# Staggering the refresh of the four gate accumulators in the recurrent loop, with shifted input blocks and new rules for instruction padding

A Trainium2 kernel in Tile, reviewed for correctness before it was run.

## The reference

~~~python
import numpy as np
import jax
import jax.numpy as jnp
def _softmax(x, axis=-1):
    return jax.nn.softmax(x, axis=axis)
def _gelu(x):
    return jax.nn.gelu(x, approximate=True)
def _silu(x):
    return jax.nn.silu(x)
def _sigmoid(x):
    return jax.nn.sigmoid(x)
def _layernorm(x, axis=-1, eps=1e-05):
    m = jnp.mean(x, axis=axis, keepdims=True)
    v = jnp.var(x, axis=axis, keepdims=True)
    return (x - m) / jnp.sqrt(v + eps)
def _scatter_add(tgt, idx, src, axis=0):
    return tgt.at[idx].add(src)
def _segment_sum(src, seg, n):
    return jax.ops.segment_sum(src, seg, n)
kernel_name = 'mk_cond_resid_d2_seqx_r4_da0455'
def setup_inputs(seed: int=0):
    np.random.seed(seed)
    _w = jnp.asarray
    def _rec_inputs():
        import jax
        import jax.numpy as jnp
        _rk = jax.random.key(seed)
        x = -0.000125 + 0.9999 * jax.random.normal(jax.random.fold_in(_rk, 1), (2, 1024, 256), jnp.float32)
        _lenS = 1024 - jax.random.randint(jax.random.fold_in(_rk, 7), (2,), 0, max(1, 1024 // 4) + 1, jnp.int32)
        _lenS2 = 1024 - jax.random.randint(jax.random.fold_in(_rk, 8), (2,), 0, max(1, 1024 // 4) + 1, jnp.int32)
        cond_1024 = -0.00493535 + 1.00056 * jax.random.normal(jax.random.fold_in(_rk, 11), (2, 256), jnp.float32)
        return (x, cond_1024)
    x, cond_1024 = _rec_inputs()
    def _L0_cond_setup():
        import jax, jax.numpy as jnp
        import numpy as np
        import math
        N, T, D, H = (64, 128, 256, 256)
        key = jax.random.key(seed)
        k1, k2, k3, k4 = jax.random.split(key, 4)
        x = jax.random.normal(k1, (N, T, D), dtype=jnp.float32)
        h0 = jax.random.normal(k2, (N, H), dtype=jnp.float32)
        Wx = jax.random.normal(k3, (D, 4 * H), dtype=jnp.float32) / math.sqrt(D)
        Wh = jax.random.normal(k4, (H, 4 * H), dtype=jnp.float32) / math.sqrt(H)
        b = jnp.zeros((4 * H,), dtype=jnp.float32)
        return {'x': x, 'h0': h0, 'Wx': Wx, 'Wh': Wh, 'b': b}
    _L0_cond_all = _L0_cond_setup()
    _L0_cond_in = {k: v for k, v in _L0_cond_all.items() if k in ('Wx', 'Wh', 'b')}
    del _L0_cond_all
    def _L1_cond_setup():
        import jax, jax.numpy as jnp
        import numpy as np
        D_MODEL = 256
        D_FF = 1024
        N_EXPERTS = 8
        TOP_K = 2
        N_SHARED = 2
        B, T = (4, 512)
        key = jax.random.key(seed)
        ks = jax.random.split(key, 9)
        Hs = D_FF // 2
        Hr = D_FF // 4
        inp = {'x': jax.random.normal(ks[0], (B, T, D_MODEL), dtype=jnp.float32), 't_emb': jax.random.normal(ks[1], (B, D_MODEL), dtype=jnp.float32), 'W_router': 0.01 * jax.random.normal(ks[2], (N_EXPERTS, 2 * D_MODEL), dtype=jnp.float32), 'router_bias': jnp.zeros((N_EXPERTS,), dtype=jnp.float32), 's_w1': 0.02 * jax.random.normal(ks[3], (N_SHARED, Hs, D_MODEL), dtype=jnp.float32), 's_w3': 0.02 * jax.random.normal(ks[4], (N_SHARED, Hs, D_MODEL), dtype=jnp.float32), 's_w2': 0.02 * jax.random.normal(ks[5], (N_SHARED, D_MODEL, Hs), dtype=jnp.float32), 'r_w1': 0.02 * jax.random.normal(ks[6], (N_EXPERTS, Hr, D_MODEL), dtype=jnp.float32), 'r_w2': 0.02 * jax.random.normal(ks[7], (N_EXPERTS, D_MODEL, Hr), dtype=jnp.float32)}
        return inp
    _L1_cond_all = _L1_cond_setup()
    _L1_cond_in = {k: v for k, v in _L1_cond_all.items() if k in ('W_router', 'router_bias', 's_w1', 's_w3', 's_w2', 'r_w1', 'r_w2')}
    del _L1_cond_all
    return {'x': x, 'cond_1024': cond_1024, 'L0_cond_Wx': _L0_cond_in['Wx'], 'L0_cond_Wh': _L0_cond_in['Wh'], 'L0_cond_b': _L0_cond_in['b'], 'L1_cond_W_router': _L1_cond_in['W_router'], 'L1_cond_router_bias': _L1_cond_in['router_bias'], 'L1_cond_s_w1': _L1_cond_in['s_w1'], 'L1_cond_s_w3': _L1_cond_in['s_w3'], 'L1_cond_s_w2': _L1_cond_in['s_w2'], 'L1_cond_r_w1': _L1_cond_in['r_w1'], 'L1_cond_r_w2': _L1_cond_in['r_w2']}
def reference(x, cond_1024, L0_cond_Wx, L0_cond_Wh, L0_cond_b, L1_cond_W_router, L1_cond_router_bias, L1_cond_s_w1, L1_cond_s_w3, L1_cond_s_w2, L1_cond_r_w1, L1_cond_r_w2):
    import jax
    import jax.numpy as jnp
    def _L0_cond_ref(x, h0, Wx, Wh, b):
        import jax, jax.numpy as jnp
        import numpy as np
        import math
        N, T, D, H = (64, 128, 256, 256)
        Hdim = h0.shape[1]
        c0 = jnp.zeros_like(h0)
        xW = jnp.einsum('ntd,dk->tnk', x, Wx) + b
        def step(carry, xw_t):
            prev_h, prev_c = carry
            a = xw_t + prev_h @ Wh
            i = jax.nn.sigmoid(a[:, :Hdim])
            f = jax.nn.sigmoid(a[:, Hdim:2 * Hdim])
            o = jax.nn.sigmoid(a[:, 2 * Hdim:3 * Hdim])
            g = jnp.tanh(a[:, 3 * Hdim:])
            next_c = f * prev_c + i * g
            next_h = o * jnp.tanh(next_c)
            return ((next_h, next_c), next_h)
        _, hs = jax.lax.scan(step, (h0, c0), xW)
        return jnp.transpose(hs, (1, 0, 2))
    def _L1_cond_ref(x, t_emb, W_router, router_bias, s_w1, s_w3, s_w2, r_w1, r_w2):
        import jax, jax.numpy as jnp
        import numpy as np
        D_MODEL = 256
        D_FF = 1024
        N_EXPERTS = 8
        TOP_K = 2
        N_SHARED = 2
        B, T = (4, 512)
        Bn, Tn, C = x.shape
        N = Bn * Tn
        x_flat = x.reshape(N, C)
        t_flat = jnp.broadcast_to(t_emb[:, None, :], (Bn, Tn, C)).reshape(N, C)
        shared_out = jnp.zeros_like(x_flat)
        for e in range(N_SHARED):
            h = jax.nn.silu(x_flat @ s_w1[e].T) * (x_flat @ s_w3[e].T)
            shared_out = shared_out + h @ s_w2[e].T
        shared_out = shared_out / N_SHARED
        router_in = jnp.concatenate([x_flat, t_flat], axis=-1)
        s = jax.nn.sigmoid((router_in @ W_router.T).astype(jnp.float32))
        sel_scores = s + router_bias
        _, topk_idx = jax.lax.top_k(sel_scores, TOP_K)
        s_sel = jnp.take_along_axis(s, topk_idx, axis=1)
        denom = jnp.sum(s_sel, axis=1, keepdims=True)
        gates = jnp.where(denom > 1e-09, s_sel / (denom + 1e-09), 1.0 / TOP_K).astype(x.dtype)
        gates_full = jnp.sum(jax.nn.one_hot(topk_idx, N_EXPERTS, dtype=x.dtype) * gates[..., None], axis=1)
        routed_out = jnp.zeros_like(x_flat)
        for e in range(N_EXPERTS):
            h = jax.nn.gelu(x_flat @ r_w1[e].T, approximate=False)
            routed_out = routed_out + h @ r_w2[e].T * gates_full[:, e:e + 1]
        out = (shared_out + routed_out) / (N_SHARED + TOP_K)
        return out.reshape(Bn, Tn, C)
    x = x + _L0_cond_ref(x, cond_1024, L0_cond_Wx, L0_cond_Wh, L0_cond_b)
    x = x + _L1_cond_ref(x, cond_1024, L1_cond_W_router, L1_cond_router_bias, L1_cond_s_w1, L1_cond_s_w3, L1_cond_s_w2, L1_cond_r_w1, L1_cond_r_w2)
    return x
_drawn_inputs = setup_inputs
def setup_inputs(seed=0):
    import zlib
    import numpy as np
    out = dict(_drawn_inputs(seed))
    spreads = {'L0_cond_b': (0.0, 0.1), 'L1_cond_router_bias': (0.0, 0.737)}
    factors = {'cond_1024': 8.0,
     'L1_cond_W_router': 8.0,
     'L1_cond_s_w1': 8.0,
     'L1_cond_s_w3': 8.0,
     'L1_cond_s_w2': 8.0,
     'L1_cond_r_w1': 5.933,
     'L1_cond_r_w2': 5.759}
    for name, (base, spread) in spreads.items():
        noise = np.random.default_rng([zlib.crc32(name.encode()), seed]).standard_normal(out[name].shape)
        drawn = base * np.exp(spread * noise) if base else spread * noise
        out[name] = jnp.asarray(drawn.astype(out[name].dtype))
    for name, factor in factors.items():
        out[name] = (out[name] * factor).astype(out[name].dtype)
    return out
~~~

## The kernel before

This version passed the check below.

~~~python
from collections import deque
from contextlib import ExitStack
import concourse.bass as bass
import concourse.tile as tile
from concourse import mybir
from concourse.masks import make_identity
from concourse._compat import with_exitstack
F32 = mybir.dt.float32
BF16 = mybir.dt.bfloat16
AF = mybir.ActivationFunctionType
ALU = mybir.AluOpType
AX = mybir.AxisListType
PSUM = bass.MemoryType.PSUM
P = 128
N = 2
T = 1024
D = 256
K = D // P
Q = 4
ROWS = P // Q
TB = ROWS // N
XB = 128
LOAD = 2
E = 8
HR = 256
NS = 2
HS = 512
TOP_K = 2
LAST = 32
GROUPS = [128] * 3 + [32] + [128] * 3 + [64] * 3 + [LAST]
PACES = [128] * 6 + [60, 60, 48, 27, 0]
FILL_BANKS = 2
ROOM = 4
ASIDE = 0.19
WARM = 5
FETCH = 256
EARLY = 12
STEP = 137
FROM, UPTO = 72, 140
WAITS = (
    0, 1, 12, 13, 14, 15, 15, 16, 17, 18, 19, 20, 21, 22, 23, 24, 25, 26, 27, 28, 29,
    30, 31, 31, 32, 33, 34, 35, 36, 37, 38, 39, 40, 41, 42, 43, 44, 45, 46, 47, 47,
    48, 49, 50, 51, 52, 53, 54, 55, 56, 57, 58, 59, 60, 61, 62, 63, 63, 64, 65, 66,
    67, 68, 69, 70, 71, 72, 73, 74, 75, 76, 77, 78, 79, 79, 80, 81, 82, 83, 84, 85,
    86, 87, 88, 89, 90, 91, 92, 93, 94, 95, 95, 96, 97, 98, 99, 100, 101, 102, 103,
    104, 105, 106, 107, 108, 109, 110, 111, 111, 112, 113, 114, 115, 116, 117, 118,
    119, 120, 121, 122, 123, 124, 125, 126, 127, 127, 128, 129, 130, 131, 132, 133,
    134, 135, 136, 137, 138, 139, 140, 141, 142, 143, 143, 144, 145, 146, 147, 148,
    149, 149, 150, 151, 152, 153, 154, 155, 156, 157, 157, 158, 159, 159, 160, 160,
    161, 162, 163, 164, 165, 165, 166, 167, 168, 169, 170, 171, 172, 173, 174, 175,
    175, 176, 177, 178, 179, 180, 181, 181, 182, 183, 184, 185, 185, 186, 187, 188,
    189, 189, 190, 191, 191, 192, 193, 193, 194, 195, 196, 197, 197, 198, 199, 200,
    201, 201, 202, 203, 204, 205, 206, 207, 207, 208, 209, 210, 211, 212, 213, 214,
    215, 216, 217, 218, 218, 219, 220, 221, 222, 223, 223, 224, 225, 226, 227, 228,
    229, 230, 231, 232, 233, 234, 235, 236, 237, 238, 239, 239, 240, 241, 242, 243,
    244, 245, 246, 247, 248, 249, 250, 251, 252, 253, 254, 255, 255, 256, 257, 258,
    259, 260, 261, 262, 263, 264, 265, 266, 267, 268, 269, 270, 271, 271, 272, 273,
    274, 275, 276, 277, 278, 279, 280, 281, 282, 283, 284, 285, 286, 287, 287, 288,
    289, 290, 291, 292, 293, 294, 295, 296, 297, 298, 299, 300, 301, 302, 303, 303,
    304, 305, 306, 307, 308, 309, 310, 311, 312, 313, 314, 315, 316, 317, 318, 319,
    319, 320, 321, 322, 323, 324, 325, 326, 327, 328, 329, 330, 331, 332, 333, 334,
    335, 335, 336, 337, 338, 339, 340, 341, 342, 343, 344, 345, 346, 347, 348, 349,
    350, 351, 351, 352, 353, 354, 355, 356, 357, 358, 359, 360, 361, 362, 363, 364,
    365, 366, 367, 367, 368, 369, 370, 371, 372, 373, 374, 375, 376, 377, 378, 379,
    380, 381, 382, 383, 383, 384, 385, 386, 387, 388, 389, 390, 391, 392, 393, 394,
    395, 396, 397, 398, 399, 399, 400, 401, 402, 403, 404, 405, 406, 407, 408, 409,
    410, 411, 412, 413, 414, 415, 415, 416, 417, 418, 419, 419, 420, 421, 421, 422,
    423, 423, 424, 425, 425, 427, 428, 430, 431, 431, 432, 433, 433, 434, 435, 435,
    436, 437, 437, 438, 439, 439, 440, 441, 444, 447, 447, 448, 449, 450, 451, 452,
    453, 454, 455, 456, 457, 460, 462, 463, 463, 464, 465, 466, 467, 468, 469, 470,
    471, 472, 473, 474, 475, 476, 479, 479, 480, 481, 482, 483, 484, 485, 486, 487,
    488, 489, 490, 491, 492, 493, 494, 495, 495, 496, 497, 498, 499, 500, 501, 502,
    503, 504, 505, 506, 507, 508, 509, 510, 511, 511, 512, 513, 514, 515, 516, 517,
    518, 519, 520, 521, 521, 522, 523, 526, 527, 527, 528, 529, 529, 530, 531, 532,
    533, 534, 535, 536, 537, 538, 539, 540, 541, 542, 543, 543, 544, 545, 546, 547,
    548, 549, 550, 551, 552, 553, 554, 555, 556, 557, 558, 559, 559, 560, 561, 562,
    563, 564, 565, 566, 567, 568, 569, 570, 571, 572, 573, 574, 575, 575, 576, 577,
    578, 579, 580, 581, 582, 583, 584, 585, 586, 587, 588, 589, 590, 591, 591, 592,
    593, 594, 595, 596, 597, 598, 599, 600, 601, 602, 603, 604, 605, 606, 607, 607,
    608, 609, 610, 611, 612, 613, 614, 615, 616, 617, 618, 619, 620, 621, 622, 623,
    623, 624, 625, 626, 627, 628, 629, 630, 631, 632, 633, 634, 635, 636, 637, 638,
    639, 639, 640, 641, 642, 643, 644, 645, 646, 647, 648, 649, 650, 651, 652, 653,
    654, 655, 655, 656, 657, 658, 659, 660, 661, 662, 663, 664, 665, 666, 667, 668,
    669, 670, 671, 671, 672, 673, 674, 675, 676, 677, 678, 679, 680, 681, 682, 683,
    684, 685, 686, 687, 687, 688, 689, 690, 691, 692, 693, 694, 695, 696, 697, 698,
    699, 700, 701, 702, 703, 703, 704, 705, 706, 707, 708, 709, 710, 711, 712, 713,
    714, 715, 716, 717, 718, 719, 719, 720, 721, 722, 723, 724, 725, 726, 727, 728,
    729, 730, 731, 732, 733, 734, 735, 735, 736, 737, 738, 739, 740, 741, 742, 743,
    744, 745, 746, 747, 748, 749, 750, 751, 751, 752, 753, 754, 755, 756, 757, 758,
    759, 760, 761, 762, 763, 764, 765, 766, 767, 767, 768, 769, 770, 771, 772, 773,
    774, 775, 776, 777, 778, 779, 780, 781, 782, 783, 783, 784, 785, 786, 787, 788,
    789, 790, 791, 792, 793, 794, 795, 796, 797, 798, 799, 799, 800, 801, 802, 803,
    804, 805, 805, 806, 807, 807, 808, 809, 810, 811, 812, 814, 815, 815, 816, 817,
    817, 818, 819, 819, 820, 821, 821, 822, 823, 823, 824, 825, 825, 826, 827, 828,
    830, 831, 831, 832, 833, 833, 834, 835, 835, 836, 837, 837, 838, 839, 840, 841,
    843, 845, 846, 847, 847, 848, 849, 850, 851, 852, 853, 854, 855, 856, 857, 858,
    859, 860, 861, 862, 862, 863, 863, 864, 865, 866, 867, 868, 869, 870, 871, 872,
    873, 874, 875, 878, 879, 879, 880, 881, 882, 883, 884, 885, 886, 887, 888, 889,
    891, 895, 895, 896, 897, 898, 899, 900, 901, 902, 903, 904, 905, 907, 910, 911,
    911, 912, 913, 914, 915, 916, 917, 918, 919, 920, 921, 922, 923, 924, 925, 926,
    927, 927, 928, 929, 930, 931, 932, 933, 934, 935, 936, 937, 938, 940, 943, 943,
    944, 945, 946, 947, 948, 949, 950, 951, 952, 953, 954, 956, 958, 959, 959, 960,
    961, 962, 963, 964, 965, 966, 967, 968, 970, 971, 972, 973, 974, 975, 975, 976,
    977, 978, 979, 980, 981, 982, 983, 984, 985, 986, 987, 988, 989, 990, 991, 991,
    992, 993, 994, 994, 997, 999, 1001, 1003, 1004, 1006, 1007, 1007, 1009, 1011,
    1017, 1019, 1020, 1021, 1022,
)
ISSUED = -188
OUT_SCALE = 1.0 / (NS + TOP_K)
RSQRT2 = 0.7071067811865476
BLOCKS = [
    (0, 0, 0), (0, 0, 1), (1, 0, 0), (1, 0, 1), (1, 1, 0), (0, 1, 0), (0, 1, 1), (1, 1, 1)
]
class Fill:
    def __init__(self):
        self.pe, self.act, self.dve = deque(), deque(), deque()
        self.aside = deque()
        self.last = False
        self.issued = ISSUED
        self.step = 0
        self.banks = FILL_BANKS
    def add(self, queue, cost, fn, lag):
        queue.append((self.step + lag, cost, fn))
    def to_act(self, cost, fn, lag=0):
        self.add(self.act, cost, fn, lag)
    def to_dve(self, cost, fn, lag=1, late=False):
        self.dve.append((self.step + lag, cost, fn, late))
    def run_dve(self, budget):
        while True:
            ready, cost, fn, late = self.dve[0] if self.dve else (0, 0.0, None, True)
            if fn and ready <= self.step and cost <= budget and not (late and self.aside):
                self.dve.popleft()
            elif self.aside and budget >= ASIDE:
                cost, fn = ASIDE, self.aside.popleft()
            else:
                return
            budget -= cost
            fn()
    def run(self, queue, budget):
        while queue and queue[0][0] <= self.step and queue[0][1] <= budget:
            _, cost, fn = queue.popleft()
            budget -= cost
            fn()
    def ready_pe(self, count, room):
        done, banks = 0, self.banks
        for opens, cost, _ in self.pe:
            if done == count or opens > banks or cost > room:
                break
            banks -= opens
            room -= cost
            done += 1
        return done
    def run_pe(self, count, room):
        done = 0
        while (
            done < count and self.pe
            and self.pe[0][0] <= self.banks and self.pe[0][1] <= room
        ):
            opens, cost, fn = self.pe.popleft()
            room -= cost
            self.banks -= opens
            fn()
            done += 1
        return done
    def let_go(self):
        self.banks += 1
@with_exitstack
def lstm_moe_kernel(
    ctx: ExitStack,
    tc: tile.TileContext,
    xT: bass.AP,
    condT: bass.AP,
    wx: bass.AP,
    wh: bass.AP,
    b: bass.AP,
    wrT: bass.AP,
    rbias: bass.AP,
    s_w1T: bass.AP,
    s_w3T: bass.AP,
    s_w2T: bass.AP,
    r_w1T: bass.AP,
    r_w2T: bass.AP,
    out: bass.AP,
):
    nc = tc.nc
    const = ctx.enter_context(tc.tile_pool(name="const", bufs=1))
    wx_sb = const.tile([P, K, 4 * D], F32, name="wx_sb")
    wh_sb = const.tile([P, K, 4 * D], F32, name="wh_sb")
    cond_sb = const.tile([P, K, N], F32, name="cond_sb")
    xT_sb = const.tile([P, K, T, N], F32, name="xT_sb")
    b_sb = const.tile([P, 4 * D // P], F32, name="b_sb")
    xT_v = xT.rearrange("(k p) t n -> p k t n", p=P)
    def load_x(t0, t1):
        for k in range(K):
            nc.sync.dma_start(out=xT_sb[:, k, t0:t1, :], in_=xT_v[:, k, t0:t1, :])
    for k in range(K):
        nc.scalar.dma_start(out=wx_sb[:, k, :], in_=wx[k * P : (k + 1) * P, :])
    load_x(0, TB)
    nc.sync.dma_start(out=b_sb, in_=b)
    nc.sync.dma_start(out=cond_sb, in_=condT.rearrange("(k p) n -> p k n", p=P))
    for k in range(K):
        nc.sync.dma_start(out=wh_sb[:, k, :], in_=wh[k * P : (k + 1) * P, :])
    load_x(TB, XB)
    wr_sb = const.tile([P, 2 * K, E], F32, name="wr_sb")
    rb_sb = const.tile([P, E], F32, name="rb_sb")
    w1_sb = const.tile([P, K, NS * HS], F32, name="w1_sb")
    w3_sb = const.tile([P, K, NS * HS], F32, name="w3_sb")
    w2_sb = const.tile([P, NS * HS // P, D], F32, name="w2_sb")
    r1_sb = const.tile([P, K, E * HR], F32, name="r1_sb")
    r2_sb = const.tile([P, E * HR // P, D], F32, name="r2_sb")
    rest = deque()
    def later(dst, src):
        rest.append((dst, src))
    def load_next():
        dst, src = rest.popleft()
        at = dst[0:1]
        while len(at.shape) > 2:
            at = at[:, 0]
        nc.vector.memset(at[:, 0:1], 0.0)
        nc.sync.dma_start(out=dst, in_=src)
    for k in range(K):
        later(xT_sb[:, k, XB : 2 * XB, :], xT_v[:, k, XB : 2 * XB, :])
    later(wr_sb, wrT.rearrange("(k p) e -> p k e", p=P))
    later(rb_sb, rbias.to_broadcast([P, E]))
    for k in range(K):
        for c in range(0, NS * HS, D):
            later(w1_sb[:, k, c : c + D], s_w1T[k * P : (k + 1) * P, c : c + D])
            later(w3_sb[:, k, c : c + D], s_w3T[k * P : (k + 1) * P, c : c + D])
    for k in range(K):
        for c in range(0, HR * E, D):
            later(r1_sb[:, k, c : c + D], r_w1T[k * P : (k + 1) * P, c : c + D])
    w2_v = s_w2T.rearrange("(c p) d -> p c d", p=P)
    r2_v = r_w2T.rearrange("(c p) d -> p c d", p=P)
    for c in range(NS * HS // P):
        later(w2_sb[:, c, :], w2_v[:, c, :])
    for c in range(E * HR // P):
        later(r2_sb[:, c, :], r2_v[:, c, :])
    for t0 in range(2 * XB, T, XB):
        for k in range(K):
            cols = slice(t0, t0 + XB)
            later(xT_sb[:, k, cols, :], xT_v[:, k, cols, :])
    SHARED = OUT_SCALE / NS
    ident = const.tile([P, P], F32, name="ident")
    make_identity(nc, ident)
    zero = const.tile([P, TB, K, N], F32, name="zero")
    nc.vector.memset(zero, 0.0)
    ident_s = const.tile([P, P], F32, name="ident_s")
    nc.vector.tensor_scalar(ident_s, ident, 1.0 / SHARED, None, ALU.mult)
    fold = const.tile([P, P // 2], F32, name="fold")
    nc.vector.tensor_add(fold, ident[:, : P // 2], ident[:, P // 2 :])
    rev = const.tile([P, E], F32, name="rev")
    nc.gpsimd.iota(
        rev,
        pattern=[[-1, E]],
        base=E,
        channel_multiplier=0,
        allow_small_or_imprecise_dtypes=True,
    )
    x2T = const.tile([P, K, T, N], F32, name="x2T")
    gates_ps = ctx.enter_context(tc.tile_pool(name="gates_ps", bufs=1, space=PSUM))
    fill_ps = ctx.enter_context(tc.tile_pool(name="fill_ps", bufs=FILL_BANKS, space=PSUM))
    cells_ps = ctx.enter_context(tc.tile_pool(name="cells_ps", bufs=1, space=PSUM))
    stepp = ctx.enter_context(tc.tile_pool(name="step", bufs=3))
    inputs = ctx.enter_context(tc.tile_pool(name="inputs", bufs=2))
    stepsp = ctx.enter_context(tc.tile_pool(name="steps", bufs=2))
    hidden = ctx.enter_context(tc.tile_pool(name="hidden", bufs=1))
    work = ctx.enter_context(tc.tile_pool(name="work", bufs=3))
    route = ctx.enter_context(tc.tile_pool(name="route", bufs=2))
    fill = Fill()
    def product(*operands, **how):
        fill.issued += 4
        nc.tensor.matmul(*operands, **how)
    def bank():
        if fill.last:
            pool, name = behind[0]
            behind.rotate(-1)
        else:
            pool, name = fill_ps, "ps_f"
        return pool.tile([P, 2, 256], F32, name=name)
    behind = deque([
        (gates_ps, "ps00"), (fill_ps, "ps_f"), (gates_ps, "ps01"),
        (gates_ps, "ps10"), (fill_ps, "ps_f"), (gates_ps, "ps11"),
    ])
    cond_lg = const.tile([P, E], F32, name="cond_lg")
    x2 = x2T.rearrange("p k t n -> p k (t n)")
    out_tn = out.rearrange("n t d -> t n d")
    def condition_scores(lg, k):
        product(
            lg, cond_b[:, k].rearrange("p s n -> p (s n)"), wr_sb[:, K + k, :],
            start=(k == 0), stop=(k == K - 1), skip_group_check=True,
        )
        if k == K - 1:
            fill.to_dve(0.25, lambda: keep_scores(lg))
    def keep_scores(lg):
        nc.vector.tensor_copy(cond_lg, lg)
        fill.let_go()
    def experts(t0, S):
        W = N * S
        NT = max(1, W // P)
        two = t0 + S == T
        PT = P if two else min(P, W)
        lag = 0 if two else 1
        mov = [x2[:, k, N * t0 : N * t0 + W] for k in range(K)]
        st = {}
        def lhs(k, i):
            return toks(mov[k], i)
        def toks(a, i):
            return a[:, i * P : i * P + min(P, W)]
        def scores(i):
            if i == 0:
                st["lg"] = bank()[:PT, :, :E]
            for r in range(0, PT, W):
                for k in range(K):
                    product(
                        st["lg"][r : min(r + W, PT), i, :], lhs(k, i), wr_sb[:, k, :],
                        start=(k == 0), stop=(k == K - 1),
                    )
            if i == NT - 1:
                fill.to_dve(0.2, add_condition)
        def big(name):
            return route.tile([P, NT, E], F32, name=name)[:PT]
        def small(name):
            return route.tile([P, NT], F32, name=name)[:PT]
        def wide(a):
            return a.unsqueeze(2).to_broadcast([PT, NT, E])
        def add_condition():
            st["z"] = big("z")
            nc.vector.tensor_add(
                st["z"], st["lg"][:, :NT, :], cond_lg[:PT].unsqueeze(1).to_broadcast([PT, NT, E])
            )
            fill.let_go()
            fill.to_act(0.25, squash, lag=1)
        def squash():
            st["s"] = big("s")
            nc.scalar.activation(st["s"], st["z"], AF.Sigmoid)
            fill.aside.extend(choose())
        def choose():
            s = st["s"]
            rev_w = rev[:PT].unsqueeze(1).to_broadcast([PT, NT, E])
            ops = []
            sel0 = big("sel")
            ops.append(lambda: nc.vector.tensor_tensor(
                sel0, s, rb_sb[:PT].unsqueeze(1).to_broadcast([PT, NT, E]), ALU.add))
            sel = sel0
            hots = []
            for j in range(TOP_K):
                m, eq, pos = small(f"m{j}"), big(f"eq{j}"), big(f"pos{j}")
                first, hot = small(f"first{j}"), big(f"hot{j}")
                ops.append(lambda m=m, sel=sel: nc.vector.tensor_reduce(m, sel, AX.X, ALU.max))
                ops.append(lambda eq=eq, sel=sel, m=m: nc.vector.tensor_tensor(
                    eq, sel, wide(m), ALU.is_equal))
                ops.append(lambda pos=pos, eq=eq: nc.vector.tensor_tensor(pos, eq, rev_w, ALU.mult))
                ops.append(lambda first=first, pos=pos: nc.vector.tensor_reduce(
                    first, pos, AX.X, ALU.max))
                ops.append(lambda hot=hot, pos=pos, first=first: nc.vector.tensor_tensor(
                    hot, pos, wide(first), ALU.is_equal))
                hots.append(hot)
                if j + 1 < TOP_K:
                    left = big(f"left{j}")
                    ops.append(lambda left=left, hot=hot, sel=sel: nc.vector.scalar_tensor_tensor(
                        left, hot, -3.0e38, sel, ALU.mult, ALU.add))
                    sel = left
            hot, picked = big("hot"), big("picked")
            den, ok, den_e, rec = small("den"), small("ok"), small("den_e"), small("rec")
            rec_ok, even = small("rec_ok"), small("even")
            scaled, evened, gate = big("scaled"), big("evened"), big("gate")
            st["gate"] = gate
            g = OUT_SCALE / 2
            ops += [
                lambda: nc.vector.tensor_add(hot, hots[0], hots[1]),
                lambda: nc.vector.tensor_mul(picked, hot, s),
                lambda: nc.vector.tensor_reduce(den, picked, AX.X, ALU.add),
                lambda: nc.vector.tensor_scalar(ok, den, 1e-9, None, ALU.is_gt),
                lambda: nc.vector.tensor_scalar(den_e, den, 1e-9, None, ALU.add),
                lambda: nc.vector.reciprocal(rec, den_e),
                lambda: nc.vector.scalar_tensor_tensor(rec_ok, rec, g, ok, ALU.mult, ALU.mult),
                lambda: nc.vector.tensor_scalar(
                    even, ok, -g / TOP_K, g / TOP_K, ALU.mult, ALU.add),
                lambda: nc.vector.tensor_tensor(scaled, picked, wide(rec_ok), ALU.mult),
                lambda: nc.vector.tensor_tensor(evened, hot, wide(even), ALU.mult),
                lambda: nc.vector.tensor_add(gate, scaled, evened),
            ]
            if two:
                st["gates"] = gates = route.tile([P, E // 2], F32, name="gates")
                for odd in range(2):
                    rows = slice(odd * W, (odd + 1) * W)
                    own = gate[rows, 0].rearrange("p (e g) -> p g e", g=2)[:, odd]
                    ops.append(lambda rows=rows, own=own: nc.vector.tensor_copy(gates[rows], own))
            return ops
        C = 2 * 256 // W
        def up(b, j):
            i, k = divmod(j, K)
            w, c = r1_sb, b * C - 2 * NS * HS // P + i
            if c < 0:
                w, c = (w1_sb, w3_sb)[i // (C // 2)], b * C // 2 + i % (C // 2)
            if j == 0:
                if b == 0:
                    st["h_s"] = hidden.tile([P, NS * HS // P, N * P], F32, name="h_s")
                    st["h_r"] = hidden.tile([P, E * HR // P, N * P], F32, name="h_r")
                st["up"] = bank().rearrange("p m (c w) -> p (m c) w", w=W)
            ps = st["up"]
            rows = W if two else P
            for r in range(0, P, rows):
                product(
                    ps[r : r + rows, i, :], w[:, k, c * P + r : c * P + r + rows], mov[k],
                    start=(k == 0), stop=(k == K - 1), skip_group_check=True,
                )
            if j == K * C - 1:
                if w is r1_sb:
                    er = work.tile([P, 2, N * P], F32, name="er")
                    er = er.rearrange("p m (c w) -> p (m c) w", w=W)
                    c -= C - 1
                    if two:
                        fill.to_act(0.4, lambda: routed_act(c, ps, er, 0, C // 2))
                        fill.to_act(0.4, lambda: routed_act(c, ps, er, C // 2, C))
                    else:
                        fill.to_act(0.65, lambda: routed_act(c, ps, er, 0, C))
                else:
                    fill.to_act(0.4, lambda: shared_act(c + 1 - C // 2, ps))
        def shared_act(c, ps):
            sg = work.tile([P, N * P], F32, name="sg").rearrange("p (c w) -> p c w", w=W)
            y = work.tile([P, N * P], F32, name="y").rearrange("p (c w) -> p c w", w=W)
            one, other = ps[:, : C // 2], ps[:, C // 2 :]
            nc.scalar.activation(sg, one, AF.Sigmoid)
            fill.to_dve(0.4, lambda: nc.vector.tensor_mul(y, one, sg), lag=lag)
            def gate():
                nc.vector.tensor_mul(st["h_s"][:, c : c + C // 2, :W], other, y)
                fill.let_go()
            fill.to_dve(0.4, gate, lag=lag)
        def routed_act(c, ps, er, i0, i1):
            nc.scalar.activation(er[:, i0:i1], ps[:, i0:i1], AF.Erf, scale=RSQRT2)
            for i in range(i0, i1, C // 2):
                fill.to_dve(0.4, lambda i=i: routed_gate(c, ps, er, i), lag=lag)
        def routed_gate(c, ps, er, i):
            j = i + C // 2
            nc.vector.scalar_tensor_tensor(
                st["h_r"][:, c + i : c + j, :W], er[:, i:j], 1.0, ps[:, i:j], ALU.add, ALU.mult
            )
            if j == C:
                fill.let_go()
        def shared_down(i, c):
            if c < 0:
                st["down"] = bank()[:PT]
                x_kqj = st["down"][:, 0, :].rearrange("p (q k j) -> p k q j", q=Q, k=K)
                for k in range(K):
                    product(
                        x_kqj[:, k], lhs(k, i), ident_s,
                        start=(k == 0), stop=False, skip_group_check=True,
                    )
                return
            last = c == NS * HS // P - 1
            product(
                st["down"][:, 0, :], toks(st["h_s"][:, c, :], i), w2_sb[:, c, :],
                start=False, stop=last, skip_group_check=True,
            )
            if last:
                ps = st["down"]
                fill.to_dve(0.45, lambda: begin_sum(i, ps))
        def begin_sum(i, ps):
            st["acc", i] = work.tile([P, D], F32, name="acc")[:PT]
            nc.vector.tensor_scalar(st["acc", i], ps[:, 0, :], SHARED, None, ALU.mult)
            fill.let_go()
        def routed_down(i, e2, j):
            if j == 0:
                st["down"] = bank()[:PT]
            ps, half, h = st["down"], j // (HR // P), j % (HR // P)
            c = (2 * e2 + half) * (HR // P) + h
            product(
                ps[:, half, :], toks(st["h_r"][:, c, :], i), r2_sb[:, c, :],
                start=(h == 0), stop=(h == HR // P - 1), skip_group_check=True,
            )
            if j == 2 * (HR // P) - 1:
                for half in range(2):
                    fill.to_dve(0.5, lambda half=half: add_expert(i, 2 * e2 + half, ps[:, half, :]), late=True)
        def add_expert(i, e, ps):
            acc = st["acc", i]
            nc.vector.scalar_tensor_tensor(
                acc, ps, st["gate"][:, i, e : e + 1], acc, ALU.mult, ALU.add
            )
            if e % 2:
                fill.let_go()
            if e == E - 1:
                t = t0 + i * (P // N)
                nc.sync.dma_start(out=out_tn[t : t + PT // N], in_=acc)
        def last_shared_down(c):
            if c < 0:
                st["down"] = bank()
                x_kqj = st["down"][:, 0, :].rearrange("p (q k j) -> p k q j", q=Q, k=K)
                for k in range(K):
                    product(
                        x_kqj[k * W : (k + 1) * W, k], mov[k], ident_s,
                        start=True, stop=False, skip_group_check=True,
                    )
                return
            ps, n = st["down"], NS * HS // P
            for g in range(2):
                product(
                    ps[g * W : (g + 1) * W, 0, :], st["h_s"][:, c + g, :W], w2_sb[:, c + g, :],
                    start=False, stop=(c + 2 == n), skip_group_check=True,
                )
            if c + 2 == n:
                fill.to_dve(0.45, lambda: begin_sum(0, ps), lag=0)
        def last_routed_down(e2):
            ps = bank()
            for h in range(HR // P):
                for g in range(2):
                    c = (2 * e2 + g) * (HR // P) + h
                    product(
                        ps[g * W : (g + 1) * W, 0, :], st["h_r"][:, c, :W], r2_sb[:, c, :],
                        start=(h == 0), stop=(h == HR // P - 1), skip_group_check=True,
                    )
            fill.to_dve(0.5, lambda: last_add(e2, ps), lag=0, late=True)
        def last_add(e2, ps):
            acc = st["acc", 0]
            if e2 < E // 2 - 1:
                cols = [slice(0, D)]
            else:
                cols = [slice(0, P), slice(P, D)]
                total = work.tile([P, D], F32, name="y")[:W]
            for i, c in enumerate(cols):
                nc.vector.scalar_tensor_tensor(
                    acc[:, c], ps[:, 0, c], st["gates"][:, e2 : e2 + 1], acc[:, c],
                    ALU.mult, ALU.add,
                )
                if len(cols) > 1:
                    both = bank()[:W, 0, :P]
                    product(both, fold, acc[:, c], start=True, stop=True)
                    nc.scalar.activation(total[:, c], both, AF.Copy)
                    nc.sync.dma_start(out=out_tn[t0 : t0 + S][:, :, c], in_=total[:, c])
            fill.let_go()
        ups = [
            (int(j == 0), W // P if W > P else 1, lambda b=b, j=j: up(b, j))
            for b in range((2 * NS * HS + E * HR) // P // C)
            for j in range(K * C)
        ]
        if two:
            fill.pe.append((1, 1, lambda: scores(0)))
            fill.pe.extend(ups)
            fill.pe.extend(
                (int(c < 0), 2, lambda c=c: last_shared_down(c))
                for c in range(-2, NS * HS // P, 2)
            )
            fill.pe.extend((1, 2, lambda e2=e2: last_routed_down(e2)) for e2 in range(E // 2))
            return
        units = [(int(i == 0), 1, lambda i=i: scores(i)) for i in range(NT)]
        units += ups
        for i in range(NT):
            units += [
                (int(c < 0), 2, lambda i=i, c=c: shared_down(i, c))
                for c in range(-1, NS * HS // P)
            ]
            for e2 in range(E // 2):
                units += [
                    (int(j == 0), 2, lambda i=i, e2=e2, j=j: routed_down(i, e2, j))
                    for j in range(2 * (HR // P))
                ]
        fill.pe.extend(units)
    EDGE = ROWS - N
    hs = []
    for i in range(2):
        flat = const.tile([P, K, TB * ROWS + ROWS], F32, name=f"h{i}")
        nc.gpsimd.memset(flat, 0.0)
        hs.append(flat)
    def h_cols(t):
        at = EDGE + t % TB * ROWS
        return hs[t // TB % 2][:, :, at : at + N]
    def h_window(t, k):
        at = EDGE + t % TB * ROWS - N * (t % TB)
        return hs[t // TB % 2][:, k, at : at + ROWS]
    x = xT_sb.rearrange("p k t n -> p k (t n)")
    blocks = {}
    made = set()
    def keep_inputs(blk, tile_, w0, w1, ps):
        nc.scalar.activation(
            blocks[blk][:, tile_, w0:w1], ps[:, : w1 - w0],
            AF.Identity, bias=b_sb[:, tile_ : tile_ + 1],
        )
        made.update((blk, tile_, w) for w in range(w0, w1, ROWS))
    def input_product(blk, tile_, k, w0, w1, ps):
        rows = P if w1 - w0 > P else ROWS
        for r in range(0, P, rows):
            product(
                ps[r : r + rows, : w1 - w0],
                wx_sb[:, k, tile_ * P + r : tile_ * P + r + rows],
                x[:, k, blk * N * XB + w0 : blk * N * XB + w1],
                start=(k == 0), stop=(k == K - 1), skip_group_check=True,
            )
    def queue_inputs(blk, w0=0):
        if w0 == 0:
            blocks[blk] = inputs.tile([P, 2 * Q, N * XB], F32, name="inputs")
        st = {}
        def unit(i, j):
            if j == 0:
                st["ps"] = bank()
            ps = st["ps"]
            input_product(blk, 2 * i + j // K, j % K, w0, N * XB, ps[:, j // K])
            if j == 2 * K - 1:
                fill.to_act(0.5, lambda: keep_inputs(blk, 2 * i, w0, N * XB, ps[:, 0]))
                fill.to_act(0.5, lambda: last(2 * i + 1, ps))
        def last(tile_, ps):
            keep_inputs(blk, tile_, w0, N * XB, ps[:, 1])
            fill.let_go()
        fill.pe.extend(
            (int(j == 0), 2, lambda i=i, j=j: unit(i, j)) for i in range(Q) for j in range(2 * K)
        )
    def inject(grp, m, pair):
        blk, g = divmod(grp, XB // TB)
        w = slice(g * ROWS, (g + 1) * ROWS)
        for q in range(Q):
            tile_ = 4 * m + 2 * (q // 2) + pair
            assert (blk, tile_, g * ROWS) in made
            product(
                ps[m][pair][q * ROWS : (q + 1) * ROWS], blocks[blk][:, tile_, w],
                ident[:, q % 2 * 64 : q % 2 * 64 + 64],
                start=True, stop=False, skip_group_check=True,
            )
    banks = [
        [gates_ps.tile([P, 4, P], F32, name=f"ps{m}{pair}") for pair in range(2)] for m in range(K)
    ]
    ps, turned = [[[a[:, j, :64] for a in b] for b in banks] for j in range(2)]
    busy = banks[0][0][:, 2:]
    def residual(grp, u0, u1):
        t0 = grp * TB - 1
        nc.vector.tensor_add(
            x2T[:, :, t0 + u0 : t0 + u1, :],
            xT_sb[:, :, t0 + u0 : t0 + u1, :],
            hs[grp % 2][:, :, EDGE : EDGE + TB * ROWS].rearrange(
                "p k (u r) -> p k u r", r=ROWS
            )[:, :, u0:u1, :N],
        )
    PAIRS = [(m, pair) for m in range(K) for pair in range(2)]
    ends, e0 = {}, 0
    for S, pace in zip(GROUPS, PACES):
        ends[e0 + S - 1] = (e0, S, pace)
        e0 += S
    assert e0 == T
    def results():
        flat = stepsp.tile([P, TB, K, 8 * N], F32, name="results")
        sgm = flat[:, :, :, : 6 * N].rearrange("p u m (a n z) -> p u m a n z", n=N, z=2)
        gf = flat[:, :, :, 6 * N :].rearrange("p u m (n z) -> p u m n z", z=2)
        for m in range(K):
            nc.scalar.activation(sgm[:, :, m, 0, :, 0], zero[:, :, m], AF.Copy)
        return sgm, gf
    nc.scalar.activation(stepp.tile([P, N], F32, name="seen0"), zero[:, 0, 0], AF.Sigmoid)
    nxt_results = results()
    cells = [cells_ps.tile([P, 3, N, 2], F32, name=f"c{m}") for m in range(K)]
    c_prev = [cells[m][:, 1] for m in range(K)]
    for m in range(K):
        nc.vector.memset(cells[m], 0.0)
    nc.vector.tensor_copy(h_cols(0), cond_sb)
    cond_b = const.tile([P, K, P // N, N], F32, name="cond_b")
    nc.vector.tensor_copy(cond_b, cond_sb.unsqueeze(2).to_broadcast([P, K, P // N, N]))
    for i in range(WARM):
        product(
            busy, ident, ident.unsqueeze(1).to_broadcast([P, 2, P]),
            start=(i == 0), stop=False, skip_group_check=True,
        )
    blocks[0] = inputs.tile([P, 2 * Q, N * XB], F32, name="inputs")
    for i in range(Q):
        first = bank()
        for j in range(2 * K):
            input_product(0, 2 * i + j // K, j % K, 0, ROWS, first[:, j // K])
        for j in range(2):
            keep_inputs(0, 2 * i + j, 0, ROWS, first[:, j])
    for m, pair in PAIRS:
        inject(0, m, pair)
    due = 12
    for t in range(T):
        fill.step = t
        grp, u = divmod(t, TB)
        if u == 0:
            sgm, gf = nxt_results
        if t == 1:
            queue_inputs(0, ROWS)
        if t == XB // 2:
            queue_inputs(1)
            due = XB
        if t == T - 1:
            residual(grp, int(t - TB in ends), TB)
        seen = set()
        for k, m, pair in BLOCKS:
            for q in range(Q):
                w0 = q * D + m * P + pair * 64
                product(
                    ps[m][pair][q * ROWS : (q + 1) * ROWS], h_window(t, k), wh_sb[:, k, w0 : w0 + 64],
                    start=False, stop=(u == TB - 1 and (m, pair) in seen), skip_group_check=True,
                )
            seen.add((m, pair))
        rows = slice(N * u, N * (u + 1))
        gates = [[a.rearrange("p (a r) -> p a r", r=ROWS)[:, :, rows] for a in b] for b in turned]
        c_new = [cells[m][:, t % 2] for m in range(K)]
        def transpose(m, pair):
            nc.vector.transpose(turned[m][pair], ps[m][pair])
        def squash(m):
            nc.scalar.activation(sgm[:, u, m, 2, :, 1], gates[m][0][:, 0], AF.Sigmoid)
            nc.scalar.activation(gf[:, u, m, :, 0], gates[m][0][:, 1], AF.Tanh)
        def squash_late(m):
            nc.scalar.activation(sgm[:, u, m, :2, :, 1], gates[m][1], AF.Sigmoid)
        def forget(m):
            nc.vector.tensor_mul(gf[:, u, m, :, 1], sgm[:, u, m, 2, :, 1], c_prev[m][:, :, 1])
        def cell(m):
            nc.vector.tensor_tensor_scan(
                c_new[m].rearrange("p n z -> p (n z)"),
                sgm[:, u, m, 0].rearrange("p n z -> p (n z)"),
                gf[:, u, m].rearrange("p n z -> p (n z)"),
                0.0, ALU.mult, ALU.add,
            )
        def squash_cell(m):
            nc.scalar.activation(cells[m][:, 2, :, 0], c_new[m][:, :, 1], AF.Tanh)
        def output(m):
            nc.vector.tensor_mul(h_cols(t + 1)[:, m], sgm[:, u, m, 1, :, 1], cells[m][:, 2, :, 0])
        transpose(0, 0)
        squash(0)
        transpose(0, 1)
        squash_late(0)
        transpose(1, 0)
        squash(1)
        forget(0)
        transpose(1, 1)
        squash_late(1)
        cell(0)
        squash_cell(0)
        forget(1)
        cell(1)
        squash_cell(1)
        for m in range(K):
            output(m)
        left = max(1, due - t)
        count = -(-len(fill.pe) // left)
        feeds = u == TB - 1 and t < T - 1
        room = ROOM // 2 if feeds else ROOM
        done = fill.ready_pe(count, room)
        fill.run_pe(count, room)
        if not done:
            product(
                busy, ident, ident.unsqueeze(1).to_broadcast(busy.shape),
                start=False, stop=False, skip_group_check=True,
            )
        fill.issued += WAITS.count(t)
        if feeds:
            for m, pair in PAIRS:
                inject((t + 1) // TB, m, pair)
        to_go = (TB - 2 - u) % TB
        then = -(fill.issued + to_go * STEP) % FETCH
        short = -(-max(0, then - UPTO if then > UPTO else then + FETCH - UPTO if then < FROM else 0) // 4)
        pads = -(-short // (to_go + 1)) if t < T - TB else 0
        while pads or not EARLY < -fill.issued % FETCH < FETCH - 2:
            product(
                busy[:ROWS, 0, :ROWS], ident[:, :ROWS], ident[:, :ROWS],
                start=False, stop=False, skip_group_check=True,
            )
            pads = max(0, pads - 1)
        if u == TB // 2 and t + TB < T:
            nxt_results = results()
        else:
            fill.run(fill.act, 0.9)
        c_prev = c_new
        if rest and t % LOAD == 0:
            load_next()
        if t == 2 * TB:
            lg = bank()[:, 0, :E]
            fill.banks -= 1
            fill.pe.extend((0, 1, lambda k=k: condition_scores(lg, k)) for k in range(K))
        if (t + 1) % XB == 0 and t + 1 + XB < T:
            queue_inputs((t + 1) // XB + 1)
        if u < TB - 1:
            fill.run_dve(0.5)
            continue
        if t < T - 1:
            residual(grp, int(grp == 0 or t - TB in ends), TB)
        if t in ends:
            residual(grp + 1, 0, 1)
            if t == T - 1:
                drain(fill)
                fill.last = True
                fill.banks += 4
            t0, S, pace = ends[t]
            experts(t0, S)
            due = t + pace
    drain(fill)
def drain(fill):
    while fill.pe or fill.act or fill.dve or fill.aside:
        fill.step += 1
        fill.run_pe(4, 100)
        fill.run(fill.act, 100.0)
        fill.run_dve(1.2)
def kernel(
    x,
    cond_1024,
    L0_cond_Wx,
    L0_cond_Wh,
    L0_cond_b,
    L1_cond_W_router,
    L1_cond_router_bias,
    L1_cond_s_w1,
    L1_cond_s_w3,
    L1_cond_s_w2,
    L1_cond_r_w1,
    L1_cond_r_w2,
):
    import numpy as np
    import concourse.bacc as bacc
    from concourse.bass_utils import run_bass_kernel_spmd
    def units(w):
        w = np.asarray(w)
        return w.reshape(Q, K, ROWS, -1).swapaxes(0, 1).reshape(w.shape)
    def early(w):
        w = np.asarray(w)
        return w.reshape(-1, 4, D)[:, [1, 3, 0, 2]].reshape(w.shape)
    def gates(w):
        w = early(w)
        return w.reshape(-1, 4, Q, K, ROWS).transpose(0, 2, 3, 1, 4).reshape(w.shape)
    def inputs(w):
        w = early(w)
        w6 = w.reshape(-1, 2, 2, 2, 2, K, ROWS)
        return w6.transpose(0, 5, 3, 1, 4, 2, 6).reshape(w.shape)
    def up(w):
        return units(np.asarray(w).transpose(2, 0, 1).reshape(D, -1))
    def down(w):
        return np.asarray(w).transpose(0, 2, 1).reshape(-1, D)
    wr = np.asarray(L1_cond_W_router).T
    ins = {
        "xT": units(np.asarray(x).transpose(2, 1, 0)),
        "condT": units(np.asarray(cond_1024).T),
        "wx": inputs(units(L0_cond_Wx)),
        "wh": gates(units(L0_cond_Wh)),
        "b": inputs(np.asarray(L0_cond_b).reshape(1, -1)).reshape(-1, P).T,
        "wrT": np.concatenate([units(wr[:D]), units(wr[D:])]),
        "rbias": np.asarray(L1_cond_router_bias).reshape(1, -1),
        "s_w1T": up(L1_cond_s_w1),
        "s_w3T": up(L1_cond_s_w3),
        "s_w2T": down(L1_cond_s_w2),
        "r_w1T": up(L1_cond_r_w1),
        "r_w2T": down(L1_cond_r_w2),
    }
    nc = bacc.Bacc("TRN2", target_bir_lowering=False, num_devices=1)
    arrays, args = {}, []
    for name, a in ins.items():
        a = np.ascontiguousarray(a)
        arrays[f"in_{name}_dram"] = a
        args.append(
            nc.dram_tensor(
                f"in_{name}_dram", a.shape, mybir.dt.from_np(a.dtype), kind="ExternalInput"
            ).ap()
        )
    args.append(nc.dram_tensor("out_dram", (N, T, D), F32, kind="ExternalOutput").ap())
    with tile.TileContext(nc) as tc:
        with tc.manual_schedule():
            lstm_moe_kernel(tc, *args)
    r = run_bass_kernel_spmd(nc, [arrays], core_ids=[0])
    return r.results[0]["out_dram"]
~~~

## The change

Previously all four PSUM gate accumulators were reloaded with input pre-activations in the same step, once every 16 steps. The new version gives each (m, pair) accumulator its own phase (7, 10, 13 or 16), so each feeding step reloads only one of them. Input blocks are stored shifted by `shift(tile_)` so that each 16-step group stays 32-aligned within one block, and a short ninth block holds the tail. The padding that keeps PE instruction fetch away from awkward points is re-derived for the new feeding steps.

~~~diff
--- before.py
+++ after.py
@@ -33,11 +33,11 @@
 ROOM = 4
 ASIDE = 0.19
 WARM = 5
 FETCH = 256
-EARLY = 12
-STEP = 137
-FROM, UPTO = 72, 140
+EARLY = 10
+MORE = 18
+END = 136
 WAITS = (
     0, 1, 12, 13, 14, 15, 15, 16, 17, 18, 19, 20, 21, 22, 23, 24, 25, 26, 27, 28, 29,
     30, 31, 31, 32, 33, 34, 35, 36, 37, 38, 39, 40, 41, 42, 43, 44, 45, 46, 47, 47,
     48, 49, 50, 51, 52, 53, 54, 55, 56, 57, 58, 59, 60, 61, 62, 63, 63, 64, 65, 66,
@@ -563,10 +563,10 @@
         hs.append(flat)
     def h_cols(t):
         at = EDGE + t % TB * ROWS
         return hs[t // TB % 2][:, :, at : at + N]
-    def h_window(t, k):
-        at = EDGE + t % TB * ROWS - N * (t % TB)
+    def h_window(t, k, place):
+        at = EDGE + t % TB * ROWS - N * place
         return hs[t // TB % 2][:, k, at : at + ROWS]
     x = xT_sb.rearrange("p k t n -> p k (t n)")
     blocks = {}
     made = set()
@@ -574,44 +574,61 @@
         nc.scalar.activation(
             blocks[blk][:, tile_, w0:w1], ps[:, : w1 - w0],
             AF.Identity, bias=b_sb[:, tile_ : tile_ + 1],
         )
-        made.update((blk, tile_, w) for w in range(w0, w1, ROWS))
+        made.update((blk, tile_, w) for w in range(w0, w1))
     def input_product(blk, tile_, k, w0, w1, ps):
         rows = P if w1 - w0 > P else ROWS
+        x0 = blk * N * XB - shift(tile_)
         for r in range(0, P, rows):
             product(
                 ps[r : r + rows, : w1 - w0],
                 wx_sb[:, k, tile_ * P + r : tile_ * P + r + rows],
-                x[:, k, blk * N * XB + w0 : blk * N * XB + w1],
+                x[:, k, x0 + w0 : x0 + w1],
                 start=(k == 0), stop=(k == K - 1), skip_group_check=True,
             )
-    def queue_inputs(blk, w0=0):
-        if w0 == 0:
+    def tokens(blk, tile_):
+        s = shift(tile_)
+        return (s if blk == 0 else 0), (s if blk == T // XB else N * XB)
+    def queue_inputs(blk, made_to=0):
+        if not made_to:
             blocks[blk] = inputs.tile([P, 2 * Q, N * XB], F32, name="inputs")
         st = {}
         def unit(i, j):
             if j == 0:
                 st["ps"] = bank()
             ps = st["ps"]
-            input_product(blk, 2 * i + j // K, j % K, w0, N * XB, ps[:, j // K])
+            tile_ = 2 * i + j // K
+            w0, w1 = tokens(blk, tile_)
+            w0 += made_to
+            if w0 < w1:
+                input_product(blk, tile_, j % K, w0, w1, ps[:, j // K])
             if j == 2 * K - 1:
-                fill.to_act(0.5, lambda: keep_inputs(blk, 2 * i, w0, N * XB, ps[:, 0]))
+                fill.to_act(0.5, lambda: keep(2 * i, ps[:, 0]))
                 fill.to_act(0.5, lambda: last(2 * i + 1, ps))
+        def keep(tile_, ps):
+            w0, w1 = tokens(blk, tile_)
+            if w0 + made_to < w1:
+                keep_inputs(blk, tile_, w0 + made_to, w1, ps)
         def last(tile_, ps):
-            keep_inputs(blk, tile_, w0, N * XB, ps[:, 1])
+            keep(tile_, ps[:, 1])
             fill.let_go()
         fill.pe.extend(
             (int(j == 0), 2, lambda i=i, j=j: unit(i, j)) for i in range(Q) for j in range(2 * K)
         )
-    def inject(grp, m, pair):
-        blk, g = divmod(grp, XB // TB)
-        w = slice(g * ROWS, (g + 1) * ROWS)
+    def phase(m, pair):
+        return 7 + 3 * (2 * m + pair)
+    def shift(tile_):
+        return N * (TB - phase(tile_ // 4, tile_ % 2))
+    def inject(t, m, pair):
+        to = min(T, t + TB if t else phase(m, pair))
         for q in range(Q):
             tile_ = 4 * m + 2 * (q // 2) + pair
-            assert (blk, tile_, g * ROWS) in made
+            blk, w0 = divmod(N * t + shift(tile_), N * XB)
+            w1 = w0 + N * (to - t)
+            assert all((blk, tile_, w) in made for w in range(w0, w1))
             product(
-                ps[m][pair][q * ROWS : (q + 1) * ROWS], blocks[blk][:, tile_, w],
+                ps[m][pair][q * ROWS : q * ROWS + w1 - w0], blocks[blk][:, tile_, w0:w1],
                 ident[:, q % 2 * 64 : q % 2 * 64 + 64],
                 start=True, stop=False, skip_group_check=True,
             )
     banks = [
@@ -658,14 +675,16 @@
     blocks[0] = inputs.tile([P, 2 * Q, N * XB], F32, name="inputs")
     for i in range(Q):
         first = bank()
         for j in range(2 * K):
-            input_product(0, 2 * i + j // K, j % K, 0, ROWS, first[:, j // K])
+            w0 = shift(2 * i + j // K)
+            input_product(0, 2 * i + j // K, j % K, w0, w0 + ROWS, first[:, j // K])
         for j in range(2):
-            keep_inputs(0, 2 * i + j, 0, ROWS, first[:, j])
+            w0 = shift(2 * i + j)
+            keep_inputs(0, 2 * i + j, w0, w0 + ROWS, first[:, j])
     for m, pair in PAIRS:
         inject(0, m, pair)
-    due = 12
+    due = 8
     for t in range(T):
         fill.step = t
         grp, u = divmod(t, TB)
         if u == 0:
@@ -676,19 +695,28 @@
             queue_inputs(1)
             due = XB
         if t == T - 1:
             residual(grp, int(t - TB in ends), TB)
+        place = {mp: t if t < phase(*mp) else (t - phase(*mp)) % TB for mp in PAIRS}
+        feeds = [mp for mp in PAIRS if (t + 1 - phase(*mp)) % TB == 0 and t + 1 < T]
         seen = set()
         for k, m, pair in BLOCKS:
             for q in range(Q):
                 w0 = q * D + m * P + pair * 64
                 product(
-                    ps[m][pair][q * ROWS : (q + 1) * ROWS], h_window(t, k), wh_sb[:, k, w0 : w0 + 64],
-                    start=False, stop=(u == TB - 1 and (m, pair) in seen), skip_group_check=True,
+                    ps[m][pair][q * ROWS : (q + 1) * ROWS],
+                    h_window(t, k, place[m, pair]), wh_sb[:, k, w0 : w0 + 64],
+                    start=False, stop=((m, pair) in feeds and (m, pair) in seen),
+                    skip_group_check=True,
                 )
             seen.add((m, pair))
-        rows = slice(N * u, N * (u + 1))
-        gates = [[a.rearrange("p (a r) -> p a r", r=ROWS)[:, :, rows] for a in b] for b in turned]
+        gates = [
+            [
+                turned[m][pair].rearrange("p (a n) -> p a n", n=ROWS)[
+                    :, :, N * place[m, pair] : N * (place[m, pair] + 1)
+                ] for pair in range(2)
+            ] for m in range(K)
+        ]
         c_new = [cells[m][:, t % 2] for m in range(K)]
         def transpose(m, pair):
             nc.vector.transpose(turned[m][pair], ps[m][pair])
         def squash(m):
@@ -726,31 +754,26 @@
         for m in range(K):
             output(m)
         left = max(1, due - t)
         count = -(-len(fill.pe) // left)
-        feeds = u == TB - 1 and t < T - 1
-        room = ROOM // 2 if feeds else ROOM
+        room = ROOM if not feeds else ROOM - 1
         done = fill.ready_pe(count, room)
         fill.run_pe(count, room)
         if not done:
             product(
                 busy, ident, ident.unsqueeze(1).to_broadcast(busy.shape),
                 start=False, stop=False, skip_group_check=True,
             )
+        for m, pair in feeds:
+            inject(t + 1, m, pair)
         fill.issued += WAITS.count(t)
-        if feeds:
-            for m, pair in PAIRS:
-                inject((t + 1) // TB, m, pair)
-        to_go = (TB - 2 - u) % TB
-        then = -(fill.issued + to_go * STEP) % FETCH
-        short = -(-max(0, then - UPTO if then > UPTO else then + FETCH - UPTO if then < FROM else 0) // 4)
-        pads = -(-short // (to_go + 1)) if t < T - TB else 0
-        while pads or not EARLY < -fill.issued % FETCH < FETCH - 2:
+        near = [any((s - phase(*mp)) % TB == 0 for mp in PAIRS) for s in (t + 2, t + 3)]
+        early, end = EARLY + MORE * any(near), END if near[0] else FETCH - 2
+        while early > -fill.issued % FETCH or end < -fill.issued % FETCH < (END + 16 if near[0] else FETCH):
             product(
                 busy[:ROWS, 0, :ROWS], ident[:, :ROWS], ident[:, :ROWS],
                 start=False, stop=False, skip_group_check=True,
             )
-            pads = max(0, pads - 1)
         if u == TB // 2 and t + TB < T:
             nxt_results = results()
         else:
             fill.run(fill.act, 0.9)
@@ -760,9 +783,9 @@
         if t == 2 * TB:
             lg = bank()[:, 0, :E]
             fill.banks -= 1
             fill.pe.extend((0, 1, lambda k=k: condition_scores(lg, k)) for k in range(K))
-        if (t + 1) % XB == 0 and t + 1 + XB < T:
+        if (t + 1) % XB == 0 and t + 1 + XB <= T:
             queue_inputs((t + 1) // XB + 1)
         if u < TB - 1:
             fill.run_dve(0.5)
             continue
~~~

## The check

The check is the build for the chip, then a run in the instruction-level simulator with its race detector on. The run must end, and the outputs must be finite and agree with the reference within bounds. The ways it can end:

A. it passes
B. a data race: two accesses to the same memory (SBUF, PSUM or DRAM) that nothing orders, a PSUM bank conflict among them
C. a semaphore race: a wait that different increments can meet, or an increment or clear that is not ordered with a wait and can change what the wait sees
D. deadlock or hang: instructions wait on each other for ever, whether the build finds the cycle, the simulator stops, or the run times out
E. NaN or inf turns up in an output or on the way
F. wrong values: finite, but they differ from the reference by more than the check allows
G. a read of memory that was never written or still holds another tile's data, or an access out of bounds
H. the build refuses the kernel: no space, an operand or instruction that the hardware rules do not allow, or a check of the builder such as low-precision accumulation
I. the chip stops the program with an error

## The review, before the run

**Window into h.** `h_window` starts at 30+32u-2·place and is 32 columns wide. With place in 0..15 it starts no earlier than 32u, after h(t-1) at 32u-2, and ends no later than 32u+62, where h(t+1) begins. It therefore holds h(t) and zeros for any place. The bounds 0 and 542 lie inside 544 columns. Safe.

**Row mapping.** The first group uses place = t and `inject(0, ...)` loads 2·phase rows. Later groups start at t = phase+16j, where 2t+shift = 32(j+1). They are aligned and never straddle a 256-column block. `gates` slices `turned` with the same place. Safe.

**Block contents.** Position w of block b holds flat token 256b-shift+w. `input_product`, `keep` and `tokens` agree on this. Block 8 reads x from 2048-shift to 2048. Tiles with zero shift skip both product and copy, yet still call `let_go`. Last injects at t = 1015, 1018 and 1021 start at position 2048, with 18, 12 and 6 rows, exactly what was made. The (1,1) accumulator ends with a full group from 1008.

**The `made` assertion, early trips.** Units queue at t=1 with cost 2 and room 4.
- Tile 0 is kept at t=2, tile 1 at 3, tile 2 at 4 and tile 3 at 5.
- Tile 4 is kept at 7. Step 8 spends its ACT turn on `results()`.
- Tile 5 is kept at 9, tile 6 at 10 and tile 7 at 11.
- Injects at iterations 6, 9, 12 and 15 need tiles {0,2}, {1,3}, {4,6} and {5,7}. All are ready.

Later, block b≥2 is queued at 128(b-1)-1 and first needed at about 128b-10. Block 1 is queued at 64 and needed at 118. Block 8 is queued at 895 and needed at 1014.

**Slots.** `inputs` has two buffers. Block b is last read by iteration 128b+111, before block b+2 is created at 128b+127. The ninth block reuses block 6's slot, free since iteration 879. No slot cycle.

**x loads.** Shifted blocks span two DMA chunks. The chunks are issued by about t=142, each before the product that needs it in program order.

**Ordering and banks.** Injects still come after the step's transposes and gate reads, so the same Tile dependencies apply as before. Filler rooms change, but the PE, ACT and DVE queues remain FIFO and bank credits are unchanged. Extra backlog only delays units.

**Padding loop.** Each pad lowers `-fill.issued % FETCH` by 4. The excluded bands are below 10 or 28, (136,152), and 255. All are left in finitely many pads. Pads write only `busy`, which is never read.

**`stop` at the end.** `feeds` is empty at T-1, so the last groups never set stop. The Trainium skill's PSUM page says `last_mm` has no observable effect. A residual risk is a bookkeeping check when `scores(0)` starts in ps00 without `skip_group_check`.

**Least trusted place: partial first injects.** For (0,0), (0,1) and (1,0), `inject(0, ...)` writes 14, 20 and 26 rows of each quadrant with start=True. The next h product covers all 32 rows with start=False.
- If start clears the quadrant and bits are per element, the remaining rows are overwritten by 0.
- The PSUM page measured that a write sets the bit for the whole quadrant column. Under that model those rows add onto never-written data, which is NaN in the simulator, and `nc.vector.transpose` copies it into `turned`.

Even then, the gate slices never read those columns before the full inject at t=7, 10 or 13 replaces every row. The output stays finite, so only a check on intermediate NaN or uninitialised reads would object. The short tail injects sit on finite old data.

**Numerics.** The same terms are added, and the extra products add exact zeros.

Chances: A 74%, B 3%, C 1%, D 3%, E 8%, F 3%, G 4%, H 3%, I 1%.

Forecast: A

## The result

The version read memory that it had not written, or went out of bounds.

~~~text
RuntimeError: Attempt to read data for psum tensor ps00_128 (id: 1) accessed memory that's partially uninitialized
~~~

## The repair

A later version passed the same check. Against the failing version:

~~~diff
--- before.py
+++ after.py
@@ -620,7 +620,7 @@
     def shift(tile_):
         return N * (TB - phase(tile_ // 4, tile_ % 2))
     def inject(t, m, pair):
-        to = min(T, t + TB if t else phase(m, pair))
+        to = min(T, t + TB)
         for q in range(Q):
             tile_ = 4 * m + 2 * (q // 2) + pair
             blk, w0 = divmod(N * t + shift(tile_), N * XB)
~~~

## Why

**What the lines do.** `inject(0, m, pair)` loads each gate accumulator before step 0. In the failing version it takes `to = min(T, t + TB if t else phase(m, pair))`. At t = 0 that is `phase(m, pair)`, which is 7, 10, 13 and 16 for the four accumulators. With N = 2, `w1 = w0 + N * (to - t)` gives 14, 20, 26 and 32 columns of the input block. The output slice `ps[m][pair][q * ROWS : q * ROWS + w1 - w0]` then covers only that many of the 32 rows in each quadrant.

**The bank named in the message.** For (0,0), the accumulator in `ps00`, each quadrant gets rows 0–13. Rows 14–31 are left, so 56 of 128 partitions are written and 72 are not, over the 64 columns of `ps[0][0]`. Nothing else in the code writes them earlier. `ps` is `a[:, 0, :64]`, which is columns 0–63 of the bank. The `WARM` products go to `busy = banks[0][0][:, 2:]`, which is columns 256–511.

**The first reads.** At t = 0, `BLOCKS` opens with (0, 0, 0). Its four products, one per quadrant, each write all 32 rows of their quadrant of `ps[0][0]` with `start=False`. After the step's products, `transpose(0, 0)` reads all 128 partitions. The accumulating product meets a range that is part written and part never written, which fits "partially uninitialized" and the name `ps00`.

The message does not say which instruction was stopped, the product or the transpose. If the simulator had overwritten the unwritten rows, the transpose would have found everything written. That makes the product's accumulate the likelier reader, but this is an inference.

**Before the change.** The old `inject` always wrote `q * ROWS : (q + 1) * ROWS`, all 32 rows, so every later accumulate had a written base.

**The repair.** The only changed line is `to = min(T, t + TB)`. For every t other than 0 it gives the same value as before, so the pass is due to the first injects alone. Tail injects and the reuse of `ps00` at the end are excluded as the cause. At t = 0, `to` is 16 and all four accumulators get 32 rows.

The data already existed: the start-up loop calls `keep_inputs(0, 2 * i + j, w0, w0 + ROWS, first[:, j])` with `w0` equal to the tile's shift. The assertion on `made` therefore holds.

**Cure or silence.** The extra rows carry inputs for steps at or past the accumulator's phase. No gate slice reads them, because `place` equals t while t is below the phase. At the phase, a full inject with `start=True` replaces every row. The repair therefore removes a real read of unwritten memory, and by this reading it leaves the result unchanged.

**What has nothing to do with it.** The short injects at t = 1015, 1018 and 1021 still write 18, 12 and 6 rows in the version that passes. Their other rows were written by earlier groups. A partial `start=True` is thus accepted where the same accumulator's old data lies beneath; here only never-written memory was refused. The new window argument, the ninth input block and the padding rules are unchanged by the repair and pass.

The evidence does not show whether the failing version's outputs would have been right (not run).

## On a chip

Probably only the checker objects. The Trainium skill's PSUM page says a matmul write sets the bits of its columns for the whole quadrant, so the products would silently add onto stale data. By the code that data stays in rows no gate slice reads until a full `start=True` inject replaces them; this was not run on a chip.

## The review in hindsight

The review found the place and the mechanism, and gave it the heading "Least trusted place: partial first injects", with the right row counts of 14, 20 and 26. It then forecast A and left G at 4%, below E at 8%.

The step that went wrong is the comfort taken from "The output stays finite, so only a check on intermediate NaN or uninitialised reads would object." The sentence is true, but outcome G of the check is just such a check. The harmlessness of the values was settled, but it was allowed to stand in for the legality of the read. The review had itself written that the rows hold "never-written data, which is NaN in the simulator". It had also quoted the measured rule that a write sets the bit for the whole quadrant column. Under that rule the next `start=False` product is a read of unwritten bytes, whoever uses the sum later.

The more lenient branch, "bits are per element, the remaining rows are overwritten by 0", was kept open although the measured rule the review cited contradicts it. The code showed the rest, that the rows had not been written. `busy` covers other columns, no memset touches `ps`, and the old `inject` had filled all 32 rows. The review was right that the short tail injects are safe because they "sit on finite old data", and the repaired version confirms this.

## What to carry to other kernels

When a change makes the opening write of a PSUM accumulator smaller, compare its rows and columns with those of every later `start=False` matmul and every whole-tile read. On trn2 the written bit behaves as one per quadrant and column, so rows outside the opening write may be accumulated onto what lies there. That the extra rows are never used later does not make the read legal in the simulator. Look hardest at the first trip, where no earlier group has left data beneath.
